# A change to a kernel

A Trainium2 kernel in raw Bass. Each change is traced through the code before it is run; then its result is given, and at the end why.

## The inputs

The reference program's inputs, by name, type and shape:

~~~text
x: float32 [8, 64, 512]
ctx_4096: float32 [8, 1601, 512]
L0_xattn_Wq_d: float32 [512, 64]
L0_xattn_W_qk: float32 [64, 512]
L0_xattn_Wkv_d: float32 [512, 32]
L0_xattn_Wv_u: float32 [32, 512]
L0_attn_freqs_cos: float32 [1, 64]
L0_attn_freqs_sin: float32 [1, 64]
L0_attn_wq: float32 [4096, 512]
L0_attn_wk: float32 [1024, 512]
L0_attn_wv: float32 [1024, 512]
L0_attn_wo: float32 [512, 4096]
L0_attn_k_cache: float32 [128, 32, 8, 128]
L0_attn_v_cache: float32 [128, 32, 8, 128]
L0_attn_block_idx: int32 [16]
L0_ffn_w1: float32 [1792, 512]
L0_ffn_mean_w1: float32 [1792, 512]
L0_ffn_w2: float32 [512, 1792]
L0_ffn_mean_w2: float32 [512, 1792]
L0_ffn_w3: float32 [1792, 512]
L0_ffn_mean_w3: float32 [1792, 512]
~~~

## The kernel

This version passes the check below. Parts that the changes do not touch are left out, as marked.

~~~python
from contextlib import ExitStack
import concourse.bass as bass
from concourse import mybir
F32 = mybir.dt.float32
F32R = mybir.dt.float32r
I32 = mybir.dt.int32
ALU = mybir.AluOpType
ACT = mybir.ActivationFunctionType
AX = mybir.AxisListType
P = 128
BANK = 512
BATCH, SEQ, DIM = 8, 64, 512
TOK = BATCH * SEQ
TT = TOK // P
DC = DIM // P
EPS = 1e-5
XH, LQ, LKV, XHD = 16, 64, 32, 32
NCTX = 1601
FULL = NCTX // P
TAIL = NCTX - FULL * P
KT = FULL + 1
XQ = XH * SEQ
QTILES = XQ // P
GROUPS = P // LKV
PER_GROUP = FULL // GROUPS
MAIN = PER_GROUP * P
SHIFT = 3 * LKV
STACK = SHIFT + 1
OW = XHD + 1
XSCALE = float(LKV) ** -0.5
NH, NKV, HD = 32, 8, 128
REP = NH // NKV
BLOCK, NBLK, TOPK = 32, 128, 16
NSEL = TOPK * BLOCK
ST = NSEL // P
KEYS = NSEL + SEQ
HALF = KEYS // 2
# ... lines 38 to 40 left out
SLOTS = 3
# ... lines 42 to 44 left out
def wait(eng, sem, count):
    if isinstance(count, int) and count <= 0:
        return
    eng.wait_ge(sem, count)
# ... lines 49 to 52 left out
        self.nc, self.ctx, self.arg, self.out = nc, ctx, arg, out
        self.address = {}
        self.psum = ctx.enter_context(nc.psum_tensor("psum", [P, 8, BANK], F32))
# ... lines 56 to 63 left out
        self.first_stage = self.sem("first_stage_reached")
# ... lines 65 to 71 left out
class LayerNorm:
    def __init__(self, core, name, ctx, parts=None, exact=None, exact_tokens=0, first_bank=0, normed=None, banks=None):
        self.core, self.parts, self.exact, self.exact_tokens, self.first_bank = core, parts, exact, exact_tokens, first_bank
        self.banks = banks
        self.stats = core.sb(f"{name}_stats", [P, TT, 6], ctx=ctx)
        self.mean_var = core.sb(f"{name}_mean_var", [P, TT, 2], ctx=ctx)
        self.rstd = core.sb(f"{name}_rstd", [P, TT], ctx=ctx)
        self.normed = normed if normed is not None else core.sb(f"{name}_normed", [P, TT, DIM], ctx=ctx)
        self.s_stats = core.sem(f"{name}_stats_done", ctx)
        self.s_agg = core.sem(f"{name}_moments_done", ctx)
        self.s_var = core.sem(f"{name}_variance_done", ctx)
        self.s_root = core.sem(f"{name}_root_done", ctx)
        self.s_rstd = core.sem(f"{name}_rstd_done", ctx)
        self.s_norm = core.sem(f"{name}_normed_done", ctx)
# ... lines 86 to 89 left out
        if exact is not None:
            self.s_exact = core.sem(f"{name}_exact_done", ctx)
    def bank(self, j):
        return self.banks[j] if self.banks else self.first_bank + j
    def turned(self, j):
        return self.core.psum[:, self.bank(j), :].rearrange("p (c t) -> p c t", c=DC)
    def normalise(self, dve):
        for j in range(TT):
            dve.bn_stats(self.stats[:, j, :], self.core.x[:, j, :]).then_inc(self.s_stats, 1)
        for j in range(TT):
            dve.wait_ge(self.s_stats, j + 1)
            dve.bn_aggr(self.mean_var[:, j, :], self.stats[:, j, :]).then_inc(self.s_agg, 1)
        dve.wait_ge(self.s_agg, TT)
        dve.tensor_scalar(self.rstd[:, :], self.mean_var[:, :, 1], EPS, None, ALU.add).then_inc(self.s_var, 1)
        dve.wait_ge(self.s_root, 1)
        dve.reciprocal(self.rstd[:, :], self.rstd[:, :]).then_inc(self.s_rstd, 1)
        dve.wait_ge(self.s_rstd, 1)
        for j in range(TT):
            dve.tensor_scalar(self.normed[:, j, :], self.core.x[:, j, :], self.mean_var[:, j, 0:1],
                              self.rstd[:, j:j + 1], ALU.subtract, ALU.mult).then_inc(self.s_norm, 1)
    def tile_variance(self, dve, j):
        dve.bn_stats(self.stats[:, j, :], self.core.x[:, j, :]).then_inc(self.s_stats, 1)
        dve.wait_ge(self.s_stats, j + 1)
# ... lines 113 to 118 stand in the diff
    def tile_normalise(self, dve, j):
        dve.wait_ge(self.s_root, j + 1)
        dve.reciprocal(self.rstd[:, j:j + 1], self.rstd[:, j:j + 1]).then_inc(self.s_rstd, 1)
        dve.wait_ge(self.s_rstd, j + 1)
        dve.tensor_scalar(self.normed[:, j, :], self.core.x[:, j, :], self.mean_var[:, j, 0:1],
                          self.rstd[:, j:j + 1], ALU.subtract, ALU.mult).then_inc(self.s_norm, 1)
    def tile_turn(self, pe, j):
        pe.wait_ge(self.s_norm, j + 1)
        for c in range(DC):
            mm = pe.transpose(self.core.psum[:, self.bank(j), c * P:(c + 1) * P],
                              self.normed[:, j, c * P:(c + 1) * P], self.core.ident[:, :])
        mm.then_inc(self.s_tr, 1)
    def tile_high(self, act, j):
        act.wait_ge(self.s_tr, j + 1)
        act.activation(self.parts[0][:, :, j * P:(j + 1) * P], self.turned(j), ACT.Copy).then_inc(self.s_high, 1)
    def tile_exact(self, act, j):
        act.wait_ge(self.s_tr, j + 1)
        act.activation(self.exact[:, :, j * P:(j + 1) * P], self.turned(j), ACT.Copy).then_inc(self.s_exact, 1)
    def tile_low(self, dve, j):
        dve.wait_ge(self.s_high, j + 1)
        cols = slice(j * P, (j + 1) * P)
        dve.tensor_tensor(self.parts[1][:, :, cols], self.turned(j), self.parts[0][:, :, cols],
                          ALU.subtract).then_inc(self.s_low, 1)
    def root(self, act):
        act.wait_ge(self.s_var, 1)
        act.activation(self.rstd[:, :], self.rstd[:, :], ACT.Sqrt).then_inc(self.s_root, 1)
    def turn(self, pe):
        for j in range(TT):
            pe.wait_ge(self.s_norm, j + 1)
            for c in range(DC):
                mm = pe.transpose(self.core.psum[:, self.first_bank + j, c * P:(c + 1) * P],
                                  self.normed[:, j, c * P:(c + 1) * P], self.core.ident[:, :])
            mm.then_inc(self.s_tr, 1)
    def copy_out(self, act):
        for j in range(TT):
            act.wait_ge(self.s_tr, j + 1)
            n = min(P, self.exact_tokens - j * P)
            if n > 0:
                act.activation(self.exact[:, :, j * P:j * P + n], self.turned(j)[:, :, 0:n],
                               ACT.Copy).then_inc(self.s_exact, 1)
# ... lines 159 to 171 left out
def load_first_context(core, ctx_t, sp, done):
    ctx = core.arg["ctx"]
    for c in range(DC):
        sp.dma_start(ctx_t[0][:, c, :], ctx[0:1, :, c, :].rearrange("a p n -> (a p) n")).then_inc(done[c], 16)
def gather_cache(core, sp, index):
    keys_by_feature = core.cache[:, 0].rearrange("p t c -> p (t c)")
    width = NKV * BLOCK
    for n in range(TOPK):
        blk = sp.value_load(index[0:1, n:n + 1], min_val=0, max_val=NBLK - 1)
        sp.dma_start(keys_by_feature[:, n * width:(n + 1) * width],
                     core.arg["k_cache"][bass.ds(blk, 1)].rearrange("a d c -> (a d) c")).then_inc(core.cache_in, 16)
        rows = slice((n * BLOCK) % P, (n * BLOCK) % P + BLOCK)
        sp.dma_start(core.cache[rows, 1, n * BLOCK // P, :],
                     core.arg["v_cache"][bass.ds(blk, 1)].rearrange("a k h d -> (a k) (h d)")
                     ).then_inc(core.cache_in, 16)
def load_kv_weights(core, kv, sp, g):
    for k, name in enumerate(("wk", "wv")):
        sp.dma_start(kv["by_feature"][:, g, k, :], core.arg[name][g]).then_inc(kv["in"][g], 16)
def load_query_weight(core, qo, sp, g, i):
    sp.dma_start(qo["wq"][:, i, :], core.arg["wq"][bass.ds(g * REP + i, 1)].rearrange("a p c -> (a p) c")
                 ).then_inc(qo["wq_in"][i], 16)
def load_output_weight(core, qo, sp, g, i):
    sp.dma_start(qo["wo"][:, i, :], core.arg["wo"][bass.ds(g * REP + i, 1)].rearrange("a p c -> (a p) c")
                 ).then_inc(qo["wo_in"][i], 16)
def load_ffn_weights(core, ffn, sp, c, par):
    raw, done = ffn["raw"][par], ffn["in"][par]
    for k, pair in enumerate((("w1", "mean_w1"), ("w3", "mean_w3"), ("w2", "mean_w2"))):
        for i, name in enumerate(pair):
            sp.dma_start(raw[:, k, i, :], core.arg[name][c * P:(c + 1) * P, :]).then_inc(done, 16)
PIECES = 4
PIECE_KEYS = 402
PIECE_AT = (0, 400, 800, NCTX - PIECE_KEYS)
PAIRS = PIECES // 2
MAXIMA = PAIRS * QTILES
UNITS = (KT + 1) // 2
ADDS = KT // 2
HALVES = 2 * KT
SCORE_BANKS = 3
U_BANK = 3
C_COPIES = 3 * (GROUPS + 1)
# ... lines 212 to 222 stand in the diff
    return (4, 6)[i % 2]
def rows_of(t):
    return P if t < FULL else TAIL
def tiles_of(u):
    return range(2 * u, min(2 * u + 2, KT))
def cross_attention(core, w, own):
    nc, arg, psum = core.nc, core.arg, core.psum
    ctx_t = w["ctx_t"]
    index = core.sb("index", [1, TOPK], I32, ctx=own)
    c_parts = core.sb("c_parts", [P, C_WIDTH], ctx=own)
    c_high = core.sb("c_high", [P, C_WIDTH], F32R, ctx=own)
    c_low = core.sb("c_low", [P, C_WIDTH], F32R, ctx=own)
    max_part = core.sb("max_part", [P, QTILES, PAIRS], ctx=own)
    probs = [core.sb(f"probs{i}", [P, XQ], ctx=own) for i in range(4)]
    sums = [core.sb(f"prob_sums{i}", [P, XQ], ctx=own) for i in range(ADDS)]
    u_all = core.sb("u_all", [P, 2, BANK], ctx=own)
    rden = core.sb("rden", [P, XH // 2], ctx=own)
    mixed = core.sb("mixed", [P, XH, XHD], ctx=own)
    w_raw = core.sb("w_raw", [P, 3, 2, PIECE], ctx=own)
    ones, c_nat, c_t, max_row, q_t, wv_u = (w[k] for k in ("ones", "c_nat", "c_t", "max_row", "q_t", "wv_u"))
    xn_t = core.over("xn_t", [P, DC, TOK], F32, "prob_sums0")
    normed = core.over("norm1_normed", [P, TT, DIM], F32, "prob_sums2")
    w_qk = core.over("w_qk", [LQ, XH, 2, LKV], F32, "prob_sums4")
    cq_t = core.over("cq_t", [LQ, TOK], F32, "prob_sums5")
    wq_d = core.over("wq_d", [P, DC, LQ], F32, "prob_sums5", 4 * TOK)
    norm = LayerNorm(core, "norm1", own, exact=xn_t, normed=normed, banks=NORM1_BANK)
    cos_col = core.sb("cos_col", [P, 1], ctx=own)
    sin_col = core.sb("sin_col", [P, 1], ctx=own)
# ... lines 251 to 258 left out
    s_rot = core.sem("angles_in", own)
    s_zero = core.sem("zeroed", own)
    s_rest = core.sem("rest_zeroed", own)
    s_mask = core.sem("masks_done", own)
    s_step = core.sem("rope_step", own)
    s_cq = core.sem("cq_done", own)
    s_cqsb = core.sem("cq_copied", own)
    s_q = core.sem("q_done", own)
    s_qhi = core.sem("q_high_done", own)
    s_qraw = core.sem("q_copied", own)
    s_qlo = [core.sem(f"q_low_done{i}", own) for i in range(2)]
# ... lines 270 to 275 left out
    s_cp = core.sem("c_parts_copied", own)
    s_chi = core.sem("c_high_done", own)
    s_clo = core.sem("c_low_done", own)
    s_ct = core.sem("c_stack_placed", own)
    s_nat = core.sem("natural_turned", own)
    s_cnat = core.sem("values_placed", own)
# ... lines 282 to 286 left out
    s_sb = core.sem("scores_done", own)
# ... lines 288 to 298 left out
    flat = {n: arg[n].rearrange("r c -> (r c)").rearrange("(p f) -> p f", p=P) for pair in wnames for n in pair}
    def prob_buffer(b, t):
        return probs[(KT * b + t) % 4]
    def units_done(b, t):
        g = KT * b + t - 4
        return (g // KT) * UNITS + (g % KT) // 2 + 1 if g >= 0 else 0
    def pairs_summed(b, t):
        g = KT * b + t - 4
        return (g // KT) * (ADDS + 1) + (g % KT) // 2 + 1 if g >= 0 else 0
# ... lines 308 to 315 stand in the diff
            def load_pieces(k, i):
                wait(sp, s_abs, 3 * (k - 1) + i + 1)
# ... lines 318 to 332 stand in the diff
            load_x(0)
            sp.dma_start(wq_d[:, :, :], arg["Wq_d"].rearrange("(c p) q -> p c q", p=P)).then_inc(s_wq, 16)
            qk = arg["W_qk"].rearrange("q (h l) -> q h l", h=XH)
            for r in range(2):
                sp.dma_start(w_qk[:, :, r, :], qk).then_inc(s_wq, 16)
            sp.dma_start(w["wkv_d"][:, :, :], arg["Wkv_d"].rearrange("(c p) l -> p c l", p=P)).then_inc(s_wkv, 16)
            load_first_context(core, ctx_t, sp, s_ctx0)
            for j in range(1, TT):
                load_x(j)
            load_context(core, ctx_t, sp, 1, 1)
            place_keys(0)
            sp.wait_ge(s_zero, 2)
# ... lines 345 to 353 stand in the diff
            for i in range(3):
                load_pieces(0, i)
            place_keys(1)
            sp.wait_ge(s_c, 2)
            load_context(core, ctx_t, sp, 3, 1)
# ... lines 359 to 374 left out
        def _(pool):
            def difference(k, i):
                pool.wait_ge(s_raw[i], 32 * (k + 1))
                pool.tensor_tensor(w_raw[:, i, 0, :], w_raw[:, i, 0, :], w_raw[:, i, 1, :],
                                   ALU.subtract).then_inc(s_diff, 1)
            def add_pair(b, u):
                pool.wait_ge(s_exp, HALVES * b + 4 * u + 4)
                wait(pool, s_den, b)
                pool.tensor_tensor(sums[u][:, :], prob_buffer(b, 2 * u)[:, :], prob_buffer(b, 2 * u + 1)[:, :],
                                   ALU.add).then_inc(s_add, 1)
            def add_tail(b):
                pool.wait_ge(s_exp, HALVES * (b + 1))
                pool.wait_ge(s_add, (ADDS + 1) * b + ADDS)
                pool.tensor_tensor(sums[ADDS - 1][0:TAIL, :], sums[ADDS - 1][0:TAIL, :],
                                   prob_buffer(b, KT - 1)[0:TAIL, :], ALU.add).then_inc(s_add, 1)
            def compressed_low(b):
                pool.wait_ge(s_chi, b + 1)
                wait(pool, s_ct, 16 * C_COPIES * b)
# ... lines 393 to 413 stand in the diff
            pool.wait_ge(s_mask, 5)
            pool.memset(max_row[:, :, :], 0.0).then_inc(s_rest, 1)
            pool.wait_ge(s_rest, 2)
            pool.memset(c_t[0:SHIFT, :, NCTX:KT * P].bitcast(F32), 0.0).then_inc(s_rest, 1)
# ... lines 418 to 423 stand in the diff
            for b in range(2, BATCH):
                pool.wait_ge(s_qhi, 2 * b + 2)
                pool.wait_ge(s_qraw, b - 1)
# ... lines 427 to 433 stand in the diff
                    if u in DIFF_AT:
                        difference(s, DIFF_AT.index(u))
                    add_pair(s, u)
                    if s == 0 and u == 0:
                        compressed_low(2)
                add_tail(s)
                if s + 3 < BATCH:
                    compressed_low(s + 3)
        @block.tensor
# ... lines 443 to 449 stand in the diff
                if b > 0:
                    pe.wait_ge(s_ctx[b % 2], 16 * (b // 2 + b % 2))
                for c in range(DC):
                    if b == 0:
                        pe.wait_ge(s_ctx0[c], 16)
                    for g in range(GROUPS):
                        pe.matmul(psum[g * LKV:(g + 1) * LKV, bank, 0:MAIN], w["wkv_d"][:, c, :],
                                  ctx_t[b % 2][:, c, g * MAIN:(g + 1) * MAIN], start=(c == 0), stop=(c == DC - 1))
                for c in range(DC):
                    for g in range(GROUPS):
                        mm = pe.matmul(psum[g * LKV:(g + 1) * LKV, bank, MAIN:C_WIDTH], w["wkv_d"][:, c, :],
# ... lines 461 to 467 stand in the diff
                pe.transpose(psum[0:TAIL, bank, MAIN:MAIN + LKV], c_parts[0:LKV, MAIN:C_WIDTH],
                             core.ident[0:LKV, 0:LKV]).then_inc(s_nat, 1)
            def max_scores(b, i):
                qt, pair = divmod(i, PAIRS)
                bank = max_bank(i)
                if i == 0:
                    pe.wait_ge(s_ct, 16 * C_COPIES * (b + 1))
                if i == 0:
                    pe.wait_ge(s_qhi, 2 * (b + 1))
                    pe.wait_ge(s_qlo[b > 1], 2 * (b - 1 if b > 1 else b + 1))
                    wait(pe, s_shift, b)
                elif i == 1 and b == 0:
                    pe.wait_ge(s_cnat, 1)
                elif i == 1 and b == 1:
# ... lines 482 to 498 stand in the diff
                for qt in range(QTILES):
                    mm = pe.transpose(psum[0:STACK, TURN_BANK + qt // 4, (qt % 4) * P:(qt % 4 + 1) * P], max_row[:, qt, :],
                                      core.ident[:, :])
                mm.then_inc(s_mt, 1)
            def scores(b, t):
                lhs = c_t[0:STACK, b % 3, t * P:t * P + rows_of(t)]
                rhs = q_t[0:STACK, b, :, :].rearrange("p h n -> p (h n)")
                for half in range(2):
                    n = HALVES * b + 2 * t + half
# ... lines 508 to 510 left out
                    pe.matmul(psum[0:rows_of(t), n % SCORE_BANKS, :], lhs,
                              rhs[:, half * BANK:(half + 1) * BANK], start=True, stop=True).then_inc(s_sb, 1)
            def values(b, u):
                tiles = tiles_of(u)
                pe.wait_ge(s_exp, HALVES * b + 2 * tiles[-1] + 2)
                if u == 0:
                    pe.wait_ge(s_cnat, b + 1)
                    wait(pe, s_u, 2 * b)
                for half in range(2):
                    cols = slice(half * BANK, (half + 1) * BANK)
                    for odd, t in enumerate(tiles):
                        at = 2 * LKV * half + LKV * odd
                        mm = pe.matmul(psum[at:at + LKV, U_BANK, :], c_nat[0:rows_of(t), b % 3, t, :],
                                       prob_buffer(b, t)[0:rows_of(t), cols],
                                       start=(u == 0), stop=(t + 2 >= KT))
                mm.then_inc(s_pv, 1)
            def denominators(b):
                if b + 3 < BATCH:
                    pe.wait_ge(s_cnat, b + 4)
                elif b + 1 < BATCH:
# ... lines 531 to 533 left out
                for k in range(ADDS // 2):
                    pe.wait_ge(s_add, (ADDS + 1) * b + (2 * k + 2 if k < ADDS // 2 - 1 else ADDS + 1))
                    for half in range(2):
                        for odd in range(2):
                            at = 2 * LKV * half + LKV * odd
                            mm = pe.matmul(psum[at:at + LKV, DEN_BANK, :], ones[:, :],
                                           sums[2 * k + odd][:, half * BANK:(half + 1) * BANK],
                                           start=(k == 0), stop=(k == ADDS // 2 - 1))
                mm.then_inc(s_den, 1)
            def mix(b):
                if b + 2 < BATCH:
                    pe.wait_ge(s_max, MAXIMA * (b + 2) + 1)
                elif b + 1 < BATCH:
                    pe.wait_ge(s_shift, BATCH)
                else:
                    pe.wait_ge(s_mix, b)
                pe.wait_ge(s_u, 2 * (b + 1))
                pe.wait_ge(s_d, 2 * (b + 1))
                for j in range(XH // 2):
                    for half in range(2):
                        mm = pe.matmul(psum[half * SEQ:(half + 1) * SEQ, MIX_BANK, j * OW:(j + 1) * OW],
# ... lines 555 to 598 stand in the diff
            turn_max(0)
            pe.wait_ge(s_qhi, 2 * BATCH)
            pe.wait_ge(s_qlo[1], 2 * (BATCH - 2))
            pe.wait_ge(s_wv, 32)
            scores(0, 0)
            scores(0, 1)
            for b in range(BATCH):
                lead = b + 1 < BATCH
                if lead:
                    max_scores(b + 1, 0)
                for u in range(UNITS - 2):
                    scores(b, 2 * u + 2)
# ... lines 611 to 641 left out
        def _(act):
            def exponential(b, t):
                rows = rows_of(t)
                for half in range(2):
                    n = HALVES * b + 2 * t + half
                    act.wait_ge(s_sb, n + 1)
# ... lines 648 to 650 left out
                    act.activation(prob_buffer(b, t)[0:rows, half * BANK:(half + 1) * BANK],
                                   psum[0:rows, n % SCORE_BANKS, :], ACT.Exp, scale=XSCALE).then_inc(s_exp, 1)
            def compressed(b):
# ... lines 654 to 656 left out
                act.activation(c_parts[:, :], psum[:, COMPRESS_BANK[b], 0:C_WIDTH], ACT.Copy).then_inc(s_cp, 1)
            def compressed_high(b):
                act.wait_ge(s_cp, b + 1)
                wait(act, s_ct, 16 * C_COPIES * b)
                act.activation(c_high[:, :], c_parts[:, :], ACT.Copy).then_inc(s_chi, 1)
            def shift_row(b):
                act.wait_ge(s_mt, b + 1)
                act.activation(q_t[SHIFT:STACK, b, :, :].rearrange("p (a h) n -> p a (h n)", a=2),
                               psum[SHIFT:STACK, TURN_BANK:TURN_BANK + 2, :], ACT.Copy).then_inc(s_shift, 1)
            def abs_sum(k, i):
                act.wait_ge(s_diff, 3 * k + i + 1)
                act.activation(w_raw[:, i, 0, :], w_raw[:, i, 0, :], ACT.Abs,
                               accum_out=core.abs_sum[:, k:k + 1, i]).then_inc(s_abs, 1)
            def copy_den(b):
                act.wait_ge(s_den, b + 1)
                wait(act, s_o, b)
                for half in range(2):
# ... lines 674 to 684 stand in the diff
            def queries_copied(b):
                if b > 5:
                    act.wait_ge(s_qlo[1], 2 * (b - 5))
# ... lines 688 to 708 stand in the diff
            compressed_high(1)
            for b in range(2, BATCH):
                queries_high(b)
                queries_copied(b)
            shift_row(0)
            for b in range(BATCH):
                for t in range(KT):
                    exponential(b, t)
                    if t == 1 and b > 0:
                        copy_den(b - 1)
                    if t == ABS_AT:
                        abs_sum(b, 0)
                    if t == 2 and b == 0:
# ... lines 722 to 733 left out
        def _(dve):
            def take_max(b, i):
                qt, pair = divmod(i, PAIRS)
                bank = max_bank(i)
# ... lines 738 to 740 left out
                dve.tensor_reduce(max_part[:, qt, pair:pair + 1], psum[:, bank:bank + 2, 0:PIECE_KEYS],
                                  AX.XY, ALU.max).then_inc(s_max, 1)
            def negate_max(b):
                dve.wait_ge(s_max, MAXIMA * (b + 1))
                wait(dve, s_mt, b)
# ... lines 746 to 752 stand in the diff
                                psum[:, bank, 0:MAIN].rearrange("p (i g l) -> p i g l", i=PER_GROUP, g=GROUPS))
                dve.tensor_copy(c_nat[0:TAIL, b % 3, FULL, :],
                                psum[0:TAIL, bank, MAIN:MAIN + LKV]).then_inc(s_cnat, 1)
            def copy_u(b):
                dve.wait_ge(s_pv, UNITS * (b + 1))
                wait(dve, s_o, b)
                for half in range(2):
                    dve.tensor_copy(u_all[0:2 * LKV, half, :],
                                    psum[half * 2 * LKV:(half + 1) * 2 * LKV, U_BANK, :]).then_inc(s_u, 1)
            def update_x(b):
                rows = slice((b % 2) * SEQ, (b % 2 + 1) * SEQ)
                out = psum[:, MIX_BANK, 0:XH // 2 * OW].rearrange("p (h w) -> p h w", h=XH // 2)
                dve.wait_ge(s_o, b + 1)
                dve.reciprocal(rden[:, :], out[:, :, XHD]).then_inc(s_rd, 1)
                dve.wait_ge(s_rd, b + 1)
                wait(dve, s_x, b // 2)
                for half in range(2):
                    at = slice(half * SEQ, (half + 1) * SEQ)
                    mm = dve.tensor_tensor(mixed[rows, half * (XH // 2):(half + 1) * (XH // 2), :],
                                           out[at, :, 0:XHD],
                                           rden[at, :].unsqueeze(2).to_broadcast([SEQ, XH // 2, XHD]), ALU.mult)
                mm.then_inc(s_mix, 1)
            def add_mixed(b):
                if b % 2:
                    dve.wait_ge(s_mix, b + 1)
                    dve.tensor_tensor(core.x[:, b // 2, :], core.x[:, b // 2, :],
                                      mixed[:, :, :].rearrange("p h d -> p (h d)"), ALU.add).then_inc(s_x, 1)
            def rope_matrix():
                dve.wait_ge(s_mask, 3)
                dve.wait_ge(s_rot, 4 * 16)
                dve.tensor_scalar(diag[:, :], core.ident[:, :], cos_col[:, 0:1], None, ALU.mult).then_inc(s_step, 1)
                dve.tensor_scalar(swap[:, :], swap[:, :], sin_col[:, 0:1], None, ALU.mult).then_inc(s_step, 1)
                dve.wait_ge(s_step, 2)
                dve.tensor_tensor(core.rope[:, :], diag[:, :], swap[:, :], ALU.add).then_inc(s_step, 1)
                dve.tensor_scalar(cos_col[:, :], cos_col[:, :], cos_col[:, 0:1], GSCALE, ALU.mult, ALU.mult).then_inc(s_step, 1)
                dve.tensor_scalar(sin_col[:, :], sin_col[:, :], sin_col[:, 0:1], GSCALE, ALU.mult, ALU.mult).then_inc(s_step, 1)
                dve.wait_ge(s_step, 5)
                dve.tensor_tensor(core.turn_square[:, :], cos_col[:, :], sin_col[:, :], ALU.add).then_inc(s_step, 1)
            dve.wait_ge(s_in[0], 16)
            norm.tile_variance(dve, 0)
            norm.tile_normalise(dve, 0)
            for b in range(2):
                for odd in range(2):
# ... lines 796 to 812 stand in the diff
                    take_max(b + 1, i)
                    if i == 1 and b > 0:
                        update_x(b - 1)
                    elif i == 1:
                        place_values(2)
# ... lines 818 to 829 left out
def rotated_keys(core, own, norm, kv, qo, xe, k_high, k_low, v_new):
    nc, arg, psum = core.nc, core.arg, core.psum
# ... lines 832 to 851 left out
    with nc.Block() as block:
# ... lines 853 to 860 left out
        def _(pe):
# ... lines 862 to 865 left out
            def new_token(g):
                pe.wait_ge(s_w[g], 32)
                wait(pe, s_nlo, g - 1)
                for c in range(DC):
                    mm = pe.matmul(psum[:, new_key_bank(g), 0:SEQ], kv_t[:, g, 0, c * P:(c + 1) * P], xe[:, c, :],
# ... lines 871 to 875 left out
                for c in range(DC):
                    mm = pe.matmul(psum[0:SEQ, new_value_bank(g), 0:P], xe[:, c, :], kv_t[:, g, 1, c * P:(c + 1) * P],
# ... lines 878 to 889 left out
        def _(act):
# ... lines 891 to 898 left out
            for g in range(NKV):
# ... lines 900 to 903 left out
                for rows in (slice(0, SEQ), slice(SEQ, 2 * SEQ)):
                    copied = act.activation(v_new[rows, g, :], psum[0:SEQ, new_value_bank(g), 0:P], ACT.Copy)
# ... lines 906 to 932 left out
def grouped_attention(core, own, qo, ffn, xh, xl, k_high, k_low, v_sel, v_new):
    nc, arg, psum = core.nc, core.arg, core.psum
# ... lines 935 to 937 left out
    q_t = [core.sb(f"query_t_{s}", [P, TOK], F32R, ctx=own) for s in ("high", "low")]
    value = [core.sb(f"value_{s}", [P, ST + 1, HD], F32R, ctx=own) for s in ("high", "low")]
    probs = core.sb("head_probs", [P, TT, KEYS], ctx=own)
# ... lines 941 to 966 left out
    with nc.Block() as block:
# ... lines 968 to 978 left out
        def _(pe):
            def queries(products):
                for k in products:
                    (a, b), c = PASSES[k // DC], k % DC
                    mm = pe.matmul(psum[:, 7, :], wq_t[a][:, c, :], (xh, xl)[b][:, c, :],
                                   start=(k == 0), stop=(k == 3 * DC - 1))
                if products[-1] == 3 * DC - 1:
                    mm.then_inc(s["q"], 1)
            def score(g, n, qt):
# ... lines 988 to 990 left out
                for half in range(2):
                    bank = 2 * (qt % 2) + half
                    keys = bass.ds(g * KEYS + half * HALF, HALF)
                    for step, (a, b) in enumerate(PASSES):
                        mm = pe.matmul(psum[:, bank, 0:HALF], q_t[a][:, qt * P:(qt + 1) * P],
                                       (k_high, k_low)[b][:, keys], start=(step == 0), stop=(step == 2))
                mm.then_inc(s["s"], 1)
            def turn_probs(g, i, qt):
                last = REP * g + i - 1
                bank = psum[:, turn_bank(qt), :]
# ... lines 1001 to 1010 left out
            def mix(last):
# ... lines 1012 to 1021 left out
                for t in range(ST):
                    mm = pe.matmul(psum[:, 6, :], value[0][:, t, :], probs_t[1][:, t, :],
                                   start=False, stop=(t == ST - 1))
                mm.then_inc(s["pv"], 1)
            def output(g, qt):
                bank = psum[:, turn_bank(qt), :]
# ... lines 1028 to 1031 left out
                for i in range(REP):
                    if i == REP - 1:
                        wait(pe, s["al"], REP * g)
                    for step, (a, b) in enumerate(PASSES):
                        mm = pe.matmul(bank, mixed_t[a][:, i, qt * P:(qt + 1) * P], wo_t[b][:, i, :],
# ... lines 1037 to 1063 left out
        def _(act):
# ... lines 1065 to 1068 left out
            def queries_high(n):
                act.wait_ge(s["q"], n + 1)
                act.activation(q_t[0][:, :], psum[:, 7, :], ACT.Copy).then_inc(s["qh"], 1)
# ... lines 1072 to 1209 left out
def feed_forward(core, own, norm, ffn, xh, xl):
    nc, arg, psum = core.nc, core.arg, core.psum
    ones = core.sb("ones", [P, P], ctx=own)
# ... lines 1213 to 1239 left out
    with nc.Block() as block:
# ... lines 1241 to 1259 left out
        def _(pe):
            def gates(c, k):
                wait(pe, s_silu if k == 0 else s_h, c - 1)
                pe.wait_ge(s_wl, 3 * c + k + 1)
                for step, (a, b) in enumerate(PASSES):
                    for i in range(DC):
                        mm = pe.matmul(psum[:, gate_bank(c, k), :], w_t[c % SLOTS][a][:, k, i * P:(i + 1) * P],
# ... lines 1267 to 1269 left out
            def down(c):
                pe.wait_ge(s_hl, c + 1)
                pe.wait_ge(s_wl, 3 * c + 3)
                for qt in range(TT):
                    for step, (a, b) in enumerate(PASSES):
                        mm = pe.matmul(psum[:, qt, :], hid[c % 2][a][:, qt * P:(qt + 1) * P],
# ... lines 1276 to 1354 left out
def layer(nc, out, **arg):
    with ExitStack() as ctx:
        core = Core(nc, ctx, arg, out)
# ... lines 1358 to 1362 left out
                "wv_u": core.sb("wv_u", [P, XH, OW], ctx=own),
                "ones": core.sb("ones_by_latent", [P, LKV], ctx=own),
                "c_nat": core.sb("c_nat", [P, 3, KT, LKV], ctx=own),
                "c_t": core.sb("c_t", [P, 3, KT * P], F32R, ctx=own),
                "max_row": core.sb("max_row", [P, QTILES, STACK], ctx=own),
                "q_t": core.sb("q_t", [STACK, BATCH, XH, SEQ], F32R, ctx=own),
# ... lines 1369 to 1375 left out
        with ExitStack() as own:
# ... lines 1377 to 1387 left out
            with ExitStack() as first:
# ... lines 1389 to 1393 left out
                norm = LayerNorm(core, "norm2", first, parts=(xh, xl), exact=xe, exact_tokens=SEQ, first_bank=3)
                rotated_keys(core, first, norm, kv, qo, xe, k_high, k_low, v_new)
            grouped_attention(core, own, qo, ffn, xh, xl, k_high, k_low, v_sel, v_new)
        with ExitStack() as own:
# ... lines 1398 to 1400 left out
            norm = LayerNorm(core, "norm3", own, parts=(xh, xl))
# ... lines 1402 to 1446 left out
~~~

## The check

Each version is built for the chip and then run in the instruction-level simulator with its race detector on. The run must end, and the outputs must be finite and agree with the reference within bounds. A version can fail by a data race, a semaphore race, a deadlock, NaN or inf, wrong values, a read of memory that it has not written, or a refusal by the build. The simulator fills memory that was never written with NaN and refuses most reads of bytes that still belong to an earlier tile. The race detector takes semaphore waits and drains, with what follows from them, as order. Queue order serves between TensorE's matmuls and transposes, except in the row-tile case below; on another engine it does not order a compute instruction's write after an earlier compute instruction's read, whatever the distance. It also counts as data races, when nothing orders them, two engines on one PSUM bank and 32-partition quadrant, reads included; two matmuls from different row tiles of one tiling mode into one bank and quadrant; and two Pool instructions in which different Q7 cores both read or both write the same 16 partitions, the cores being counted from each operand's start partition. A wait on an engine's compute instruction covers its earlier compute instructions. Most reads of SBUF or PSUM bytes last written under another tensor's name are refused, padding included.

## Change 1, to the kernel above

~~~diff
--- before.py
+++ after.py
@@ -113,6 +113,24 @@
         dve.bn_aggr(self.mean_var[:, j, :], self.stats[:, j, :]).then_inc(self.s_agg, 1)
         dve.wait_ge(self.s_agg, j + 1)
         dve.tensor_scalar(self.rstd[:, j:j + 1], self.mean_var[:, j, 1:2], EPS, None, ALU.add).then_inc(self.s_var, 1)
+    def rest_variance(self, dve):
+        for j in range(1, TT):
+            dve.bn_stats(self.stats[:, j, :], self.core.x[:, j, :]).then_inc(self.s_stats, 1)
+        for j in range(1, TT):
+            dve.wait_ge(self.s_stats, j + 1)
+            dve.bn_aggr(self.mean_var[:, j, :], self.stats[:, j, :]).then_inc(self.s_agg, 1)
+        dve.wait_ge(self.s_agg, TT)
+        dve.tensor_scalar(self.rstd[:, 1:TT], self.mean_var[:, 1:TT, 1], EPS, None, ALU.add).then_inc(self.s_var, 1)
+    def rest_root(self, act):
+        act.wait_ge(self.s_var, 2)
+        act.activation(self.rstd[:, 1:TT], self.rstd[:, 1:TT], ACT.Sqrt).then_inc(self.s_root, 1)
+    def rest_normalise(self, dve):
+        dve.wait_ge(self.s_root, 2)
+        dve.reciprocal(self.rstd[:, 1:TT], self.rstd[:, 1:TT]).then_inc(self.s_rstd, 1)
+        dve.wait_ge(self.s_rstd, 2)
+        for j in range(1, TT):
+            dve.tensor_scalar(self.normed[:, j, :], self.core.x[:, j, :], self.mean_var[:, j, 0:1],
+                              self.rstd[:, j:j + 1], ALU.subtract, ALU.mult).then_inc(self.s_norm, 1)
     def tile_root(self, act, j):
         act.wait_ge(self.s_var, j + 1)
         act.activation(self.rstd[:, j:j + 1], self.rstd[:, j:j + 1], ACT.Sqrt).then_inc(self.s_root, 1)
@@ -212,11 +230,13 @@
 C_WIDTH = MAIN + TAIL
 DIFF_AT = (0, 1, 2)
 ABS_AT = 3
-COMPRESS_BANK = (4, 6, 6) + (4,) * (BATCH - 3)
+COMPRESS_BANK = (4, 3, 6) + (4,) * (BATCH - 3)
+NATURAL_BANK = (5, 2, 7) + (5,) * (BATCH - 3)
 TURN_BANK, DEN_BANK, MIX_BANK = 6, 4, 6
-NORM1_BANK = (0, 2, 3, 1)
-QUERY_BANK = (0, 1, 2, 0, 3, 2, 1, 0)
-QUERIES_AT = {4: 2, 5: 3, 6: 4, 8: 5, 10: 6, 12: 7}
+NORM1_BANK = (2, 3, 6, 7)
+LATENT_BANK = (2, 3)
+QUERY_BANK = (0, 0, 2, 0)
+QUERIES_AT = {4: 1, 7: 2, 10: 3}
 def max_bank(i):
     if i < 2:
         return (6, 4)[i]
@@ -308,8 +328,15 @@
     def query_copy(b, odd):
         return probs[(b - 2) % 4][0:LKV, odd * BANK:(odd + 1) * BANK].rearrange("p (h n) -> p h n", h=XH // 2)
     def query_bank(b, odd, rows):
-        at = 2 * LKV * odd
-        return psum[at:at + rows, QUERY_BANK[b], :].rearrange("p (h n) -> p h n", h=XH // 2)
+        at, bank = 2 * LKV * odd, QUERY_BANK[b // 2]
+        heads = psum[at:at + rows, bank:bank + 2, :].rearrange("p k (h n) -> p (k h) n", n=P)
+        return heads[:, :, (b % 2) * SEQ:(b % 2 + 1) * SEQ]
+    def place_part(eng, b, row, part):
+        for g in range(GROUPS):
+            eng.dma_start(c_t[row:row + LKV, b % 3, g * MAIN:(g + 1) * MAIN].bitcast(F32),
+                          part[g * LKV:(g + 1) * LKV, 0:MAIN].bitcast(F32)).then_inc(s_ct, 16)
+        eng.dma_start(c_t[row:row + LKV, b % 3, FULL * P:NCTX].bitcast(F32),
+                      part[0:LKV, MAIN:C_WIDTH].bitcast(F32)).then_inc(s_ct, 16)
     with nc.Block() as block:
         @block.sync
         def _(sp):
@@ -318,15 +345,13 @@
                 for j, n in enumerate(wnames[i]):
                     sp.dma_start(w_raw[:, i, j, :], flat[n][:, k * PIECE:(k + 1) * PIECE]).then_inc(s_raw[i], 16)
             def place_keys(b):
+                wait(sp, s_sb, HALVES * (b - 2))
                 sp.wait_ge(s_chi, b + 1)
+                place_part(sp, b, 0, c_high)
+                if b > 0:
+                    place_part(sp, b, 2 * LKV, c_high)
                 sp.wait_ge(s_clo, b + 1)
-                wait(sp, s_sb, HALVES * (b - 2))
-                for row, part in ((0, c_high), (LKV, c_low), (2 * LKV, c_high)):
-                    for g in range(GROUPS):
-                        sp.dma_start(c_t[row:row + LKV, b % 3, g * MAIN:(g + 1) * MAIN].bitcast(F32),
-                                     part[g * LKV:(g + 1) * LKV, 0:MAIN].bitcast(F32)).then_inc(s_ct, 16)
-                    sp.dma_start(c_t[row:row + LKV, b % 3, FULL * P:NCTX].bitcast(F32),
-                                 part[0:LKV, MAIN:C_WIDTH].bitcast(F32)).then_inc(s_ct, 16)
+                place_part(sp, b, LKV, c_low)
             x = arg["x"].rearrange("b n e -> (b n) e")
             def load_x(j):
                 sp.dma_start(core.x[:, j, :], x[j * P:(j + 1) * P, :]).then_inc(s_in[j], 16)
@@ -345,9 +370,6 @@
             for base in (0, LKV):
                 sp.dma_start(wv_u[base:base + LKV, :, 0:XHD],
                              arg["Wv_u"].rearrange("l (h d) -> l h d", h=XH)).then_inc(s_wv, 16)
-            for col, angle in ((cos_col, arg["cos"]), (sin_col, arg["sin"])):
-                for odd in range(2):
-                    sp.dma_start(col[odd:P:2, 0:1], angle.rearrange("a i -> i a")).then_inc(s_rot, 16)
             sp.dma_start(index[:, :], arg["block_idx"].rearrange("(a k) -> a k", a=1)).then_inc(s_idx, 16)
             sp.wait_ge(s_c, 1)
             load_context(core, ctx_t, sp, 2, 0)
@@ -393,21 +415,23 @@
                 pool.tensor_tensor(c_low[:, :], c_parts[:, :], c_high[:, :], ALU.subtract).then_inc(s_clo, 1)
             pool.memset(core.ident[:, :], 0.0).then_inc(s_zero, 1)
             pool.memset(swap[:, :], 0.0).then_inc(core.first_stage, 1)
-            pool.memset(wv_u[:, :, :], 0.0).then_inc(s_zero, 1)
-            pool.memset(ones[:, :], 1.0).then_inc(s_rest, 1)
-            pool.wait_ge(s_zero, 2)
-            pool.wait_ge(core.first_stage, 1)
-            pool.wait_ge(s_rest, 1)
+            pool.wait_ge(s_zero, 1)
             pool.affine_select(out=core.ident[:, :], in_=core.ident[:, :], compare_op=ALU.not_equal, fill=1.0,
                                base=0, pattern=[[-1, P]], channel_multiplier=1).then_inc(s_mask, 1)
             pair = swap[:, :].rearrange("p (i e) -> p i e", e=2)
             pool.wait_ge(s_mask, 1)
+            pool.wait_ge(core.first_stage, 1)
             pool.affine_select(out=pair[:, :, 0], in_=pair[:, :, 0], compare_op=ALU.not_equal, fill=1.0,
                                base=-1, pattern=[[-2, P // 2]], channel_multiplier=1).then_inc(s_mask, 1)
             pool.wait_ge(s_mask, 2)
             pool.affine_select(out=pair[:, :, 1], in_=pair[:, :, 1], compare_op=ALU.not_equal, fill=-1.0,
                                base=0, pattern=[[-2, P // 2]], channel_multiplier=1).then_inc(s_mask, 1)
+            pool.memset(ones[:, :], 1.0).then_inc(s_rest, 1)
             pool.wait_ge(s_mask, 3)
+            pool.wait_ge(s_rest, 1)
+            pool.wait_ge(norm.s_norm, 1)
+            pool.memset(wv_u[:, :, :], 0.0).then_inc(s_zero, 1)
+            pool.wait_ge(s_zero, 2)
             for n, base in enumerate((2 * LKV, 3 * LKV)):
                 pool.wait_ge(s_mask, 3 + n)
                 pool.memset(wv_u[base:base + 1, :, XHD:XHD + 1], 1.0).then_inc(s_mask, 1)
@@ -418,6 +442,8 @@
             pool.wait_ge(s_rest, 3)
             pool.memset(c_t[SHIFT:STACK, :, :].bitcast(F32), 1.0).then_inc(s_rest, 1)
             pool.wait_ge(s_rest, 4)
+            pool.memset(q_t[SHIFT:STACK, :, :, :].bitcast(F32), 0.0).then_inc(s_rest, 1)
+            pool.wait_ge(s_rest, 5)
             compressed_low(0)
             compressed_low(1)
             pool.wait_ge(s_clo, 2)
@@ -427,7 +453,7 @@
                 for odd in range(2):
                     pool.tensor_tensor(q_t[2 * LKV:SHIFT, b, odd:XH:2, :], query_copy(b, odd),
                                        q_t[0:LKV, b, odd:XH:2, :], ALU.subtract).then_inc(s_qlo[1], 1)
-            pool.wait_ge(s_q, BATCH)
+            pool.wait_ge(s_q, TT)
             pool.wait_ge(s_qlo[1], 2 * (BATCH - 2))
             for s in range(BATCH):
                 for u in range(ADDS):
@@ -443,7 +469,9 @@
         def _(pe):
             def compress(b):
                 bank = COMPRESS_BANK[b]
-                if b in (1, 2):
+                if b == 1:
+                    pe.wait_ge(s_cqsb, 2)
+                elif b == 2:
                     pe.wait_ge(s_max, MAXIMA * (b - 1) + 1)
                 elif b > 2:
                     pe.wait_ge(s_max, MAXIMA * (b - 1) - 1)
@@ -461,7 +489,7 @@
                                        ctx_t[b % 2][:, c, FULL * P:NCTX], start=(c == 0), stop=(c == DC - 1))
                 mm.then_inc(s_c, 1)
             def natural(b):
-                bank = COMPRESS_BANK[b] + 1
+                bank = NATURAL_BANK[b]
                 pe.wait_ge(s_cp, b + 1)
                 for i in range(PER_GROUP):
                     pe.transpose(psum[:, bank, i * P:(i + 1) * P], c_parts[:, i * P:(i + 1) * P], core.ident[:, :])
@@ -482,17 +510,17 @@
                     pe.wait_ge(s_max, MAXIMA - 1)
                 elif i == 1:
                     pe.wait_ge(s_d, 2 * (b - 1))
-                elif i == 3 and b < 2:
-                    pe.wait_ge(s_cnat, b + 2)
-                elif i == 3:
+                elif i == 3 and b == 1:
+                    pe.wait_ge(s_cnat, 3)
+                elif i == 3 and b > 1:
                     pe.wait_ge(s_mix, b - 1)
                 else:
                     pe.wait_ge(s_max, MAXIMA * b + (2 if i == 2 else i - 1))
                 for k in range(2):
                     at = PIECE_AT[2 * pair + k]
                     mm = pe.matmul(psum[:, bank + k, 0:PIECE_KEYS],
-                                   q_t[0:SHIFT, b, 2 * qt:2 * qt + 2, :].rearrange("p h n -> p (h n)"),
-                                   c_t[0:SHIFT, b % 3, at:at + PIECE_KEYS], start=True, stop=True)
+                                   q_t[0:STACK, b, 2 * qt:2 * qt + 2, :].rearrange("p h n -> p (h n)"),
+                                   c_t[0:STACK, b % 3, at:at + PIECE_KEYS], start=True, stop=True)
                 mm.then_inc(s_sa, 1)
             def turn_max(b):
                 pe.wait_ge(s_neg, b + 1)
@@ -555,44 +583,43 @@
                                        u_all[:, half, j * SEQ:(j + 1) * SEQ], wv_u[:, half * (XH // 2) + j, :],
                                        start=True, stop=True)
                 mm.then_inc(s_o, 1)
-            def latent_queries(j):
-                pe.wait_ge(norm.s_exact, j + 1)
+            def latent_queries(k):
+                a, b = ((0, 1), (1, TT))[k]
+                pe.wait_ge(norm.s_exact, b)
                 pe.wait_ge(s_wq, 3 * 16)
                 for c in range(DC):
-                    mm = pe.matmul(psum[0:LQ, NORM1_BANK[j], 0:P], wq_d[:, c, :], xn_t[:, c, j * P:(j + 1) * P],
+                    mm = pe.matmul(psum[0:LQ, LATENT_BANK[k], 0:(b - a) * P], wq_d[:, c, :], xn_t[:, c, a * P:b * P],
                                    start=(c == 0), stop=(c == DC - 1))
                 mm.then_inc(s_cq, 1)
-            def queries(b):
-                pe.wait_ge(s_cqsb, b // 2 + 1)
-                if b == 3:
-                    pe.wait_ge(s_qlo[0], 2)
-                elif b in (5, 7):
-                    pe.wait_ge(s_qraw, 1 if b == 5 else 2)
+            def queries(j):
+                pe.wait_ge(s_cqsb, 1 if j == 0 else 2)
+                if j == 1:
+                    pe.wait_ge(s_qhi, 4)
+                    pe.wait_ge(s_qlo[0], 4)
+                elif j == 2:
+                    pe.wait_ge(s_cp, 2)
+                    pe.wait_ge(s_cnat, 2)
+                elif j == 3:
+                    pe.wait_ge(s_qraw, 2)
                 for h in range(0, XH, 2):
-                    mm = pe.matmul(psum[:, QUERY_BANK[b], h // 2 * SEQ:(h // 2 + 1) * SEQ], w_qk[:, h:h + 2, :, :],
-                                   cq_t[:, b * SEQ:(b + 1) * SEQ], start=True, stop=True)
+                    mm = pe.matmul(psum[:, QUERY_BANK[j] + h // 8, (h // 2 % 4) * P:(h // 2 % 4 + 1) * P],
+                                   w_qk[:, h:h + 2, :, :], cq_t[:, j * P:(j + 1) * P], start=True, stop=True)
                 mm.then_inc(s_q, 1)
             pe.wait_ge(s_mask, 1)
             norm.tile_turn(pe, 0)
             latent_queries(0)
             queries(0)
-            queries(1)
             pe.wait_ge(s_wkv, 16)
             compress(0)
             natural(0)
-            norm.tile_turn(pe, 1)
-            norm.tile_turn(pe, 2)
+            for j in range(1, TT):
+                norm.tile_turn(pe, j)
             latent_queries(1)
-            latent_queries(2)
-            pe.wait_ge(s_qhi, 4)
-            pe.wait_ge(s_qlo[0], 4)
-            norm.tile_turn(pe, 3)
-            latent_queries(3)
             for i in range(MAXIMA):
                 max_scores(0, i)
                 if i == 1:
                     compress(1)
-                if i == 2:
+                if i == 3:
                     natural(1)
                 if i in QUERIES_AT:
                     queries(QUERIES_AT[i])
@@ -674,11 +701,12 @@
                     act.activation(u_all[2 * LKV:P, half, :],
                                    psum[half * 2 * LKV:(half + 1) * 2 * LKV, DEN_BANK, :],
                                    ACT.Copy).then_inc(s_d, 1)
-            def latent_copied(j):
-                act.wait_ge(s_cq, j + 1)
-                act.activation(cq_t[:, j * P:(j + 1) * P], psum[0:LQ, NORM1_BANK[j], 0:P], ACT.Copy).then_inc(s_cqsb, 1)
+            def latent_copied(k):
+                a, b = ((0, P), (P, TOK))[k]
+                act.wait_ge(s_cq, k + 1)
+                act.activation(cq_t[:, a:b], psum[0:LQ, LATENT_BANK[k], 0:b - a], ACT.Copy).then_inc(s_cqsb, 1)
             def queries_high(b):
-                act.wait_ge(s_q, b + 1)
+                act.wait_ge(s_q, b // 2 + 1)
                 for odd in range(2):
                     act.activation(q_t[0:2 * LKV, b, odd:XH:2, :], query_bank(b, odd, 2 * LKV),
                                    ACT.Copy).then_inc(s_qhi, 1)
@@ -688,21 +716,22 @@
                 for odd in range(2):
                     copied = act.activation(query_copy(b, odd), query_bank(b, odd, LKV), ACT.Copy)
                 copied.then_inc(s_qraw, 1)
+            for col, angle in ((cos_col, arg["cos"]), (sin_col, arg["sin"])):
+                for odd in range(2):
+                    act.dma_start(col[odd:P:2, 0:1], angle.rearrange("a i -> i a")).then_inc(s_rot, 16)
             norm.tile_root(act, 0)
             norm.tile_exact(act, 0)
             latent_copied(0)
             queries_high(0)
             queries_high(1)
-            for j in range(1, TT):
-                norm.tile_root(act, j)
             compressed(0)
             compressed_high(0)
-            norm.tile_exact(act, 1)
-            norm.tile_exact(act, 2)
+            act.wait_ge(s_chi, 1)
+            place_part(act, 0, 2 * LKV, c_high)
+            norm.rest_root(act)
+            for j in range(1, TT):
+                norm.tile_exact(act, j)
             latent_copied(1)
-            latent_copied(2)
-            norm.tile_exact(act, 3)
-            latent_copied(3)
             act.wait_ge(s_rest, 1)
             act.activation(warm[:, :], ones[:, 0:1], ACT.Exp)
             compressed(1)
@@ -746,7 +775,7 @@
                 dve.tensor_reduce(max_row[:, :, SHIFT], max_part[:, :, :], AX.X, ALU.max,
                                   negate=True).then_inc(s_neg, 1)
             def place_values(b):
-                bank = COMPRESS_BANK[b] + 1
+                bank = NATURAL_BANK[b]
                 dve.wait_ge(s_nat, b + 1)
                 wait(dve, s_pv, UNITS * (b - 2))
                 dve.tensor_copy(c_nat[:, b % 3, 0:FULL, :].rearrange("p (g i) l -> p i g l", g=GROUPS),
@@ -796,17 +825,17 @@
                     dve.wait_ge(s_qhi, 2 * b + odd + 1)
                     dve.tensor_tensor(q_t[2 * LKV:SHIFT, b, odd:XH:2, :], query_bank(b, odd, LKV),
                                       q_t[0:LKV, b, odd:XH:2, :], ALU.subtract).then_inc(s_qlo[0], 1)
+            rope_matrix()
             for j in range(1, TT):
                 dve.wait_ge(s_in[j], 16)
-                norm.tile_variance(dve, j)
-                norm.tile_normalise(dve, j)
+            norm.rest_variance(dve)
+            norm.rest_normalise(dve)
             place_values(0)
             for i in range(MAXIMA):
                 take_max(0, i)
-                if i == 2:
+                if i == 3:
                     place_values(1)
             negate_max(0)
-            rope_matrix()
             for b in range(BATCH):
                 lead = b + 1 < BATCH
                 for i in range(MAXIMA if lead else 0):
~~~

### Trace

1. Hunks in diff order.
- LayerNorm gains `rest_variance`, `rest_root` and `rest_normalise` for tiles 1 to 3 together (`s_stats`, `s_agg`, `s_var`, `s_root`, `s_rstd`, `s_norm`).
- Bank tables: `COMPRESS_BANK[1]` becomes 3, `NATURAL_BANK` is new, `NORM1_BANK` is (2,3,6,7), `LATENT_BANK` is (2,3), and `QUERY_BANK` has one entry per token tile.
- `query_bank` now spans two banks, with column half `b % 2`. `place_part` is new.
- SP: `place_keys` is reordered, leaving row block 64 of b=0 to ACT. The cos/sin loads leave SP.
- Pool: the `ones` and `wv_u` memsets move later; row 96 of `q_t` is zeroed; the wait is now `s_q >= TT`.
- PE: `compress(1)`, `natural` and `max_scores` (96 to 97 rows) change; `latent_queries` and `queries` work per group; the order changes.
- ACT: new DMAs, `latent_copied(k)`, `queries_high` waits on `b // 2 + 1`, new order.
- DVE: `rope_matrix` moves earlier, norms are grouped, and `place_values(1)` comes at i == 3.

2. Norm counters. Tile 0 leaves `s_stats`, `s_agg`, `s_var`, `s_root`, `s_rstd` and `s_norm` at 1. `rest_variance` raises `s_stats` to 2, 3, 4 and waits for `j + 1` = 2, 3, 4. `s_agg` reaches 4 = TT, and `s_var` goes to 2. `rest_root` waits for 2, `s_root` becomes 2, `s_rstd` 2, and `s_norm` 2 to 4. `tile_turn(j)` waits for `j + 1`. The shapes `rstd[:, 1:TT]` and `mean_var[:, 1:TT, 1]` are both [P, 3]. This closes.

3. Does ACT's wait in front of `rest_root` make a cycle? `act.wait_ge(s_chi, 1)` needs `compressed_high(0)`, which needs `s_cp` 1, hence `compress(0)` on PE. PE issues that before any tile 1 turn. DVE reaches `rest_variance` after `rope_matrix`, which needs `s_mask` 3 and `s_rot` 64. ACT issues the four `s_rot` DMAs first, and Pool reaches `s_mask` 3 before its new `s_norm` wait. There is no cycle.

4. `s_ct`. GROUPS = 2, so a `place_part` is 3 DMAs and C_COPIES = 9. For b=0 SP issues 6 and ACT 3, in total 144. The waits ask for 144 times a batch count, so they need the full count from both queues. `place_keys(1)` needs `s_chi >= 2`, and `compressed_high(1)` follows `s_ct` 144 through `wait(act, s_ct, 16 * C_COPIES * b)`. No increment of batch 1 can fill a wait for batch 0.

5. Are rows 96 of `q_t` and `c_t` written before `max_scores(0, 0)`? Pool waits `s_rest` 5 after both memsets and then runs `compressed_low(0)`. SP waits `s_clo` 1 before the last `place_part`, and PE waits `s_ct` 144. Zero times one adds nothing. `shift_row(b)` overwrites the row only after `s_mt`, which PE raises after that batch's `max_scores`. This closes.

6. Pool masks. `s_zero` 1 is the `ident` memset and 2 is `wv_u`. SP waits `s_zero` 2 before its wv DMAs. The `s_mask` values 4 and 5 still come from the two rows of ones, after `s_zero` 2. Nothing is left open.

7. Query shapes. For j = 0, h = 0, 2, 4, 6 fill bank 0 at columns 0, 128, 256, 384, and h = 8 to 14 fill bank 1. Each matmul gives 128 partitions: an even head on 0 to 63 and an odd head on 64 to 127. `query_bank(b, odd, rows)` reads [rows, 8, 64], where k and h merge since 512 = 4 × 128. `q_t[.., odd:XH:2, :]` has 8 heads by 64. The values are right.

8. Who reads banks 0 and 1 after `queries(0)`? Batches 0 and 1 now both use `QUERY_BANK[0]` = 0; the columns differ (0 to 63 and 64 to 127 of each block) but the banks do not. The old table had banks 0 and 1 for them. ACT issues, in order, high(0, even), high(0, odd), high(1, even), high(1, odd). Each is `act.activation(q_t[0:2 * LKV, b, odd:XH:2, :], query_bank(b, odd, 2 * LKV), ACT.Copy)`, on partitions 0 to 63 or 64 to 127. The only wait is `act.wait_ge(s_q, b // 2 + 1)`, which is `s_q >= 1` for both batches.

9. DVE does `dve.wait_ge(s_qhi, 2 * b + odd + 1)` and then subtracts with `query_bank(b, odd, LKV)` as input. For b=0, even, it waits for `s_qhi` 1 and reads banks 0 and 1, partitions 0 to 31, quadrant 0. ACT's high(0, odd) is in quadrants 2 and 3, so that pair is apart. ACT's high(1, even) reads banks 0 and 1, quadrants 0 and 1.

10. Does anything order DVE's subtraction for b=0, even, against high(1, even)? DVE raises `s_qlo[0]`, and its waiter is PE in `queries(1)`, far later. ACT takes no wait on `s_qlo[0]` between `queries_high(0)` and `queries_high(1)`. DVE waits for `s_qhi` 1, whereas high(1, even) raises it to 3. Neither is before the other. The same holds for the odd pair on quadrant 2: DVE waits for `s_qhi` 2, and high(1, odd) raises it to 4. The Trainium skill's PSUM page says ACT and DVE reads of one bank and quadrant collide even on disjoint columns, so the separate column halves do not help. The check counts such reads as a data race.

11. Could time keep them apart? High(0, odd) lies between, and the DVE instruction may end first, but this is not a semaphore order. Between ACT and DVE the race detector takes only waits and drains, with what follows from them.

12. The remaining banks. `latent_queries(1)` uses bank 3 after `s_exact` 4. `compress(1)` waits `s_cqsb` 2 before reusing bank 3. `max_scores(0, 0)` on banks 6 and 7 follows PE's own wait for `s_exact` 4. `max_scores(0, 1)` waits `s_cnat` 1 for banks 4 and 5. `natural(1)` on bank 2 follows `s_cqsb`. `queries(1)` waits `s_qhi` 4 and `s_qlo[0]` 4. `queries(2)` on banks 2 and 3 waits `s_cp` 2 and `s_cnat` 2. `queries(3)` waits `s_qraw` 2. For batches 2 and up both readers, `queries_high` and `queries_copied`, are ACT, and Pool reads the copy in `probs`, so the fault does not recur there.

13. The earlier `rope_matrix` writes `diag` and `core.rope`; the allocation of `diag` is left out, so no finding rests on it.

14. The counters, the shared `s_ct` and the new 97-row reads hold. The fault met first is in the opening phase: ACT's `queries_high(1)` and DVE's low part of batch 0 read the same PSUM banks 0 and 1 and the same quadrant with no order, on every schedule as the detector sees it. The forecast is a data race through a PSUM bank conflict.

Verdict before the run: it fails with a data race (chance of passing: 5 in 100).

### Result

The version failed with a data race.

~~~text
PsumBankConflict: PSUM bank conflict (core 0): DVE READ(psum) and the earlier Activation READ(psum) both use PSUM bank 0, partitions 0-31, and nothing orders them: the earlier instruction is Activation instruction #10 and engine DVE is only synchronized with Activation instructions through #8.
Prior Instruction I-2697 : ACT Activation wait:S[q_done]>=1 out=[dt.float32r@q_t_set+1024:[[8192, 64], [128, 8], [1, 64]]] in=[dt.float32@psum_set+64:[[4096, 64], [128, 8], [1, 64]], 0, 1, 0] func=ActivationFunctionType.Copy  update:S[q_high_done]++1
Current Instruction I-3526 : DVE TensorTensor wait:S[q_high_done]>=1 out=[dt.float32r@q_t_set+524288:[[8192, 32], [128, 8], [1, 64]]] in=[dt.float32@psum_set:[[4096, 32], [128, 8], [1, 64]], dt.float32r@q_t_set:[[8192, 32], [128, 8], [1, 64]]] op=AluOpType.subtract  update:S[q_low_done0]++1
~~~

## Trying a fix

Steps 8 to 10 found it: the message's ACT read waits `q_done` >= 1 and its offset 64 is batch 1, even; DVE's waits `q_high_done` >= 1 for batch 0, on bank 0, partitions 0-31. `queries_high(1)` must wait for `s_qlo[0]`, half by half.

~~~diff
--- before.py
+++ after.py
@@ -709,4 +709,6 @@
                 act.wait_ge(s_q, b // 2 + 1)
                 for odd in range(2):
+                    if b == 1:
+                        act.wait_ge(s_qlo[0], odd + 1)
                     act.activation(q_t[0:2 * LKV, b, odd:XH:2, :], query_bank(b, odd, 2 * LKV),
                                    ACT.Copy).then_inc(s_qhi, 1)
~~~

ACT's batch 1 even read now follows DVE's batch 0 even subtraction at `s_qlo[0]` 1, and the odd read follows at 2. The overlaps that remain are in quadrants 0-1 against 2-3. Those two DVE instructions need only `s_qhi` 1 and 2, raised earlier by ACT, so no cycle forms. The main remaining risk is a hidden fault, chiefly the earlier `rope_matrix` writing `diag`, whose allocation is left out. The other traced bank reuses appear ordered. Chance of passing: 82 in 100.

The patched version passed the check.

The pass confirms that the two waits on `s_qlo[0]` order both pairs, the even and the odd, and that nothing hidden behind it fails the check; the patched version was not run on a chip. It cures the fault. ACT's batch 1 read of a half can no longer overlap DVE's batch 0 subtraction there; the shared banks stay. DVE could instead wait for `s_qhi` 3 and 4 before the batch 0 subtractions (not run).

## Why change 1 failed

Two engines' reads of one PSUM bank and 32-partition quadrant need an order that follows from waits or drains, whatever their columns. The rule comes from the check's text, and the Trainium skill's PSUM page supports it: ScalarE and VectorE reads overlapping there raised `PSUM_COLLISION`. Before the change, batch 1's queries had bank 1. On a chip the reads would collide if the two overlap in time (not run).

The trace in hindsight. The forecast before the first run was right. Steps 8 to 10 decided it.

Step 4 is false in "GROUPS = 2, so a `place_part` is 3 DMAs and C_COPIES = 9". GROUPS = 128 / 32 = 4, so it is 5 DMAs and C_COPIES = 15. SP issues 10 and ACT 5 for b=0, and the total is 240, not "144". Step 5 repeats "PE waits `s_ct` 144"; it is 240. The conclusions stand, since each wait still asks for the full count.

Step 10 is false in "its waiter is PE in `queries(1)`": `max_scores(0, 0)` waits on `s_qlo[0]` first, for 2. That is PE too, so ACT stays unordered in the failing version. The patched version makes ACT a waiter on it as well.

Step 13 left `diag` open because its allocation is not printed, and the forecast of the fix named it as a risk. The pass of the patched version shows no fault there.

To carry over. When a change packs results that two engines read from separate PSUM banks into one bank at different columns, check every ScalarE and VectorE read pair by bank and quadrant, and find the wait or drain that orders each pair.
